# Window attention, feed-forward and causal rotary attention blocks over four sequences

A Trainium2 kernel in raw Bass, and a series of changes to it. Each change is traced through the code, then its result is given.

The kernel prepares weights once, then runs `feed_forward`, `attention_b` and a second `feed_forward` per sequence, with an all-engine barrier between blocks and semaphores inside them. In `attention_b` the Tensor engine forms each head's row scores in `row_scores`, the Vector engine takes their row maxima, and pairs of heads have those maxima transposed by `max_turn`, split into two fp16 parts by `max_hi` (Scalar) and `max_lo` (Vector), and sent by the sync queue into rows 64 and 65 of `qs`. `column_scores` then yields shifted scores, which the Scalar engine exponentiates into `pt`. Scalar and Vector write the fp16 part `ph`, Pool and Vector write the remainder `pl`, all in rings of `PR = 3` slots. `values` multiplies both parts by `va`, `turn` transposes the result, and the Vector engine normalises it and adds it to `X`.

## The inputs

The reference program's inputs, by name, type and shape:

~~~text
L0_attn_a_x: float32 [4, 512, 256]
L0_attn_a_qkv_w: float32 [16, 48]
L0_attn_a_conv_w0: float32 [8, 1, 3, 3]
L0_attn_a_conv_b0: float32 [8]
L0_attn_a_conv_w1: float32 [8, 1, 3, 3]
L0_attn_a_conv_b1: float32 [8]
L0_attn_a_proj_w: float32 [16, 16]
L0_attn_a_proj_b: float32 [16]
L0_attn_a_ln_w: float32 [16]
L0_attn_a_ln_b: float32 [16]
L0_attn_b_w_qkv: float32 [768, 256]
L0_attn_b_b_qkv: float32 [768]
L0_ffn_gate_W_packed: int32 [2048, 128]
L0_ffn_gate_scales: float32 [2048, 8]
L0_ffn_up_W_packed: int32 [2048, 128]
L0_ffn_up_scales: float32 [2048, 8]
L0_ffn_down_W_packed: int32 [256, 1024]
L0_ffn_down_scales: float32 [256, 64]
~~~

## The kernel

This version passes the check below. Parts that the changes do not touch are left out, as marked.

~~~python
from contextlib import ExitStack
import numpy as np
import concourse.bass as bass
from concourse import mybir
P = 128
B, ROWS, D = 4, 512, 256
RT = ROWS // P
KT = D // P
CH = 16
HCH = CH // 2
WIN = 8
HALVES = D // (WIN * CH)
WG = RT * HALVES
BLK = WIN * HCH
F = 2048
NCH = F // P
QB = 32
NH, HD = 16, 16
HG = P // HD
OW = 64
OUT = 2 * (HD + 1)
PR = 3
EPS = 1e-5
NEG = -1e30
X_EXP = 11
W_EXP = 12
I_EXP = -8
WB_EXP = 6
MAX_EXP = 8
C_ID, C_MQK, C_MKQ, C_COS, C_SIN = 0, 128, 256, 384, 896
C_BOTH = 1408
C_ALL = C_BOTH + OUT
QK_STRIP = {3: (0, 512), 2: (512, 384), 0: (896, 128), 1: (1024, 256)}
KQ_STRIP = {0: (0, 512), 1: (512, 384), 3: (896, 128), 2: (1024, 256)}
STRIPS = 1280
TAKEN = (1, 3, 3, 4)
MATRICES = ("gate", "up", "down")
SIGNALS = """
# ... lines 39 to 57 left out
def program(nc, x, a_qkv_blocks, a_shifted_blocks, a_proj_blocks, a_taps, a_conv_bias, a_proj_w, a_rows,
# ... lines 59 to 61 left out
    ALU = mybir.AluOpType
    ACT = mybir.ActivationFunctionType
    AX = mybir.AxisListType
    ctx = ExitStack()
    with ctx:
        def sb(name, shape, dt=f32):
            return ctx.enter_context(nc.sbuf_tensor(name, shape, dt))
        s = {}
        for name in SIGNALS:
            s[name] = ctx.enter_context(nc.semaphore(name))
# ... lines 72 to 130 left out
        banks = ctx.enter_context(nc.psum_tensor("banks", [P, 8, 512], f32))
        def bank(i, n=1):
            return banks[:, i:i + n, :].rearrange("p a b -> p (a b)")
        def chain(eng, sem):
            count = [0]
            def link(ins):
                count[0] += 1
                ins.then_inc(sem, 1)
                eng.wait_ge(sem, count[0])
            return link
        def ln_gather(dve, link):
            for j in range(RT):
                ins = nc.vector.bn_aggr(mv[:, j, :], stats[:, j, :])
            link(ins)
            nc.vector.tensor_scalar(veps[:], mv[:, :, 1], EPS, 2.0 ** (-2 * X_EXP), ALU.add, ALU.mult
                                    ).then_inc(s["var_ready"], 1)
        def ln_root(pool):
            pool.wait_ge(s["var_ready"], 1)
            nc.gpsimd.tensor_tensor(rstd[:], veps[:], half_neg[:, 0:RT], ALU.pow).then_inc(s["rstd_ready"], 1)
        def ln_apply(dve, src):
            dve.wait_ge(s["rstd_ready"], 1)
            for j in range(RT):
                nc.vector.tensor_scalar(xn[:, j, :], src[:, j, :], mv[:, j, 0:1], rstd[:, j:j + 1],
                                        ALU.subtract, ALU.mult).then_inc(s["xn_ready"], 1)
        def keep_clock(o, count):
            for _ in range(count):
                nc.tensor.matmul(o, w_hi[0][:, 0:P], w_hi[0][:, 0:ROWS], start=True, stop=True)
        def transpose_rows(pe, columns, wait_products):
            keep_clock(bank(0), wait_products)
            for j in range(RT):
                pe.wait_ge(s["xn_ready"], j + 1)
                for kt in range(KT):
                    ins = nc.tensor.transpose(bank(6 + kt)[:, j * P:(j + 1) * P], columns(xn[:, j, :], kt), ident)
            ins.then_inc(s["xt_ready"], 1)
            keep_clock(bank(0), 3)
# ... lines 166 to 179 left out
        R = 3
# ... lines 181 to 188 left out
        LAG = 2
# ... lines 190 to 199 left out
        def window_view(t, br, which=None):
            v = t[:, :, which, :] if which is not None else t.rearrange("p a b c -> p a (b c)")
            v = v.rearrange("p a (b c) -> p a b c", c=HCH)
            return v if br == 0 else v.rearrange("p a b c -> p b a c")
        A_STEPS = 16
# ... lines 205 to 220 left out
        def a_qk_products(pool, br, gs):
            q, k = (window_view(qkv[br], br, w) for w in range(2))
            for g in gs:
                if br:
                    pool.wait_ge(s["a_qk_summed"], g // 2 + 1)
                nc.gpsimd.tensor_tensor(
                    prod[:, g, :].rearrange("p (i j c) -> p i j c", i=WIN, j=WIN),
                    q[:, g].unsqueeze(2).broadcast_to([P, WIN, WIN, HCH]),
                    k[:, g].unsqueeze(1).broadcast_to([P, WIN, WIN, HCH]), ALU.mult
                ).then_inc(s["a_qk_ready"], 1)
        def a_av_products(eng, br, gs, ready):
            v = window_view(qkv[br], br, 2)
            for g in gs:
                if br:
                    eng.wait_ge(s["a_av_summed"], g // 2 + 1)
                (nc.gpsimd if ready == "a_av_ready" else nc.vector).tensor_tensor(
                    prod[:, g, :].rearrange("p (i c j) -> p i c j", i=WIN, j=WIN),
                    score[br][:, g].unsqueeze(2).broadcast_to([P, WIN, HCH, WIN]),
                    v[:, g].rearrange("p j c -> p c j").unsqueeze(1).broadcast_to([P, WIN, HCH, WIN]),
                    ALU.mult).then_inc(s[ready], 1)
# ... lines 241 to 365 left out
        def a_qk_sums(dve, link, br, n):
            dve.wait_ge(s["a_qk_ready"], WG * br + 2 * n + 2)
            nc.vector.tensor_reduce(score[br][:, 2 * n:2 * n + 2].rearrange("p g i j -> p (g i j)"),
                                    prod[:, 2 * n:2 * n + 2].rearrange("p g (s c) -> p (g s) c", c=HCH),
                                    AX.X, ALU.add).then_inc(s["a_qk_summed"], 1)
        def a_score_shift(dve, link, br):
            dve.wait_ge(s["a_qk_summed"], 4 * (br + 1))
            s64 = score[br][:].rearrange("p g i j -> p (g i) j")
            link(nc.vector.tensor_reduce(smx[:], s64, AX.X, ALU.max))
            nc.vector.tensor_tensor(s64, s64, smx[:].unsqueeze(2).broadcast_to([P, WG * WIN, WIN]),
                                    ALU.subtract).then_inc(s["a_score_shifted"], 1)
        def a_prob_sums(dve, link, br):
            dve.wait_ge(s["a_exp2_ready" if br else "a_exp_ready"], 1)
            r = rsum[br][:].rearrange("p g i -> p (g i)")
            link(nc.vector.tensor_reduce(r, score[br][:].rearrange("p g i j -> p (g i) j"), AX.X, ALU.add))
            link(nc.vector.reciprocal(r, r))
        def a_av_sums(dve, link, br, n):
            o = window_view(xbr[br], br)
            dve.wait_ge(s["a_av_ready"], 6 * br + (2, 3, 5, 6)[n])
            if n % 2:
                dve.wait_ge(s["a_av_own_ready"], 2 * br + n // 2 + 1)
            for g in (2 * n, 2 * n + 1):
                ins = nc.vector.tensor_reduce(
                    o[:, g], prod[:, g, :].rearrange("p (i c j) -> p i c j", c=HCH, j=WIN), AX.X, ALU.add)
            ins.then_inc(s["a_av_summed"], 1)
        def a_branch_end(dve, link, br):
            o = window_view(xbr[br], br)
            dve.wait_ge(s["a_av_summed"], 4 * (br + 1))
            link(nc.vector.tensor_tensor(o, o, rsum[br][:].unsqueeze(3).broadcast_to([P, WG, WIN, HCH]), ALU.mult))
            nc.vector.tensor_tensor(o, o, window_view(qkv[br], br, 3), ALU.add).then_inc(s["a_branch_ready"], 1)
        def a_vector(dve, link, stage, i):
            full = [P, RT * CH, CH]
# ... lines 398 to 479 left out
        CODES_AT = {(0, 0): 0, (0, 3): 1, (0, 10): 2}
        BITS_AT = {(0, 1): 0, (0, 4): 1, (0, 12): 2}
        VALUES_AT = {(0, 2): 0, (0, 8): 1, (1, 3): 2}
        SCALE_AT = {(0, 0): 0, (0, 3): 1, (0, 8): 2}
        HIGH_AT = {(0, 2): 0, (0, 8): 1, (1, 3): 2}
        LOW_AT = {(0, 3): 0, (0, 13): 1, (1, 5): 2}
# ... lines 486 to 516 left out
        def prepare(b):
            with nc.Block() as block:
# ... lines 519 to 534 left out
                    def attn_a(dst, src):
                        sp.dma_start(dst, src).then_inc(s["attn_a_weights_in"], 16)
                    def attn_b(dst, src):
                        sp.dma_start(dst, src).then_inc(s["attn_b_weights_in"], 16)
# ... lines 539 to 574 left out
                    def between(at):
                        if at in LOW_AT:
                            m = LOW_AT[at]
                            pool.wait_ge(s["weight_hi_ready"], m + 1)
                            nc.gpsimd.tensor_tensor(w_lo[m][:], wf, w_hi[m][:], ALU.subtract
                                                    ).then_inc(s["weight_lo_ready"], 1)
# ... lines 581 to 596 left out
                def _(act):
                    def between(at):
                        if at in SCALE_AT:
                            m = SCALE_AT[at]
                            act.wait_ge(s["scale_factor_ready"], 1)
                            act.wait_ge(s[MATRICES[m] + "_scale_in"], 16 if m < 2 else 16 * (F // D))
                            nc.scalar.activation(scale[m % 2], scale[m % 2], ACT.Copy, scale=rpow2[:, m:m + 1]
                                                 ).then_inc(s["scale_scaled"], 1)
                        if at in HIGH_AT:
                            m = HIGH_AT[at]
                            act.wait_ge(s["weight_f32_ready"], m + 1)
                            nc.scalar.activation(w_hi[m][:], wf, ACT.Copy).then_inc(s["weight_hi_ready"], 1)
# ... lines 609 to 622 left out
                def _(pe):
                    pe.wait_ge(s["conv_bias_ready"], 1)
                    pe.wait_ge(s["attn_a_weights_in"], 16 * 8)
                    nc.tensor.matmul(bank(0)[:, 0:CH], conv_bias_wide[:], proj[:], start=True, stop=True
                                     ).then_inc(s["conv_bias_projected"], 1)
                    pe.wait_ge(s["consts_in"], 16)
                    pe.wait_ge(s["blocks_ready"], 1)
                    for i in range(A_STEPS):
                        a_tensor(pe, 0, i)
                    pe.wait_ge(s["a_qkv_out"], WG)
                    for i in range(A_STEPS):
                        a_tensor(pe, 1, i)
                @block.vector
                def _(dve):
# ... lines 637 to 657 left out
                    link(nc.vector.tensor_tensor(bd1[:, 3], shifted[:, 0], shifted[:, 1], ALU.add))
                    nc.vector.tensor_tensor(bd1[:, 3], bd1[:, 3], shifted[:, 2], ALU.add
                                            ).then_inc(s["blocks_ready"], 1)
                    for i in range(1, A_STEPS):
                        a_vector(dve, link, 0, i)
                        weights_vector(dve, link, (0, i))
                    dve.wait_ge(s["conv_bias_projected"], 1)
                    link(nc.vector.tensor_tensor(pb_, pb_, bank(0)[:, 0:CH], ALU.add))
                    for rows, w, mean in ((bdp[:], WIN, centre[:]),
                                          (pb_.unsqueeze(1), 1, centre[:, 0:1])):
                        n = rows.shape[0]
                        link(nc.vector.tensor_reduce(mean, rows, AX.X, ALU.add))
                        link(nc.vector.tensor_scalar(mean, mean, -1.0 / CH, None, ALU.mult))
                        link(nc.vector.tensor_tensor(rows, rows, mean.unsqueeze(2).broadcast_to([n, w, CH]), ALU.add))
                    dve.wait_ge(s["consts_in"], 16)
                    nc.vector.tensor_copy(masks[:, 0, :], ident)
# ... lines 674 to 688 left out
        def feed_forward(b, stage, next_b):
            last = stage == 1
            side = next_b is not None
            with nc.Block() as block:
                @block.sync
                def _(sp):
                    if side:
                        a_sync(sp, stage, next_b, True)
                    if last:
                        sp.wait_ge(s["f_done"], RT)
                        sp.dma_start(out[bass.ds(b, 1)].rearrange("o (j p) w -> p (o j) w", p=P), xn
                                     ).then_inc(s["x_out_stored"], 16)
                        if not side:
                            sp.wait_ge(s["x_out_stored"], 16)
                @block.gpsimd
                def _(pool):
                    ln_root(pool)
                    for i in range(NCH):
                        pool.wait_ge(s["inter_hi_ready"], i + 1)
                        if i >= R:
                            pool.wait_ge(s["down_used"], i - R + 1)
                        nc.gpsimd.tensor_tensor(il[i % R], inter[i % R], ih[i % R], ALU.subtract
                                                ).then_inc(s["inter_lo_ready"], 1)
                        if side:
                            a_gpsimd(pool, stage, i)
# ... lines 714 to 718 left out
                    def square(i):
                        act.wait_ge(s["gate_ready"], i + 1)
                        if i >= 2:
                            act.wait_ge(s["cubic_ready"], i - 1)
                        nc.scalar.activation(sq[i % 2], bank(i % 2), ACT.Square, scale=c_sq[:, 0:1]
                                             ).then_inc(s["square_ready"], 1)
# ... lines 725 to 743 left out
                def _(pe):
                    transpose_rows(pe, lambda r, kt: r.rearrange("p (m k) -> p k m", k=KT)[:, kt],
                                   12 if stage == 0 else 6)
                    def hidden(m, i, o):
                        n = 0
                        for w, xx, ready in ((w_hi[m], xh, "xt_evacuated"), (w_lo[m], xh, None),
                                             (w_hi[m], xl, "xt_lo_ready")):
                            for kt in range(KT):
                                if i == m == 0 and ready:
                                    pe.wait_ge(s[ready], kt + 1)
                                c = kt * F + i * P
                                ins = nc.tensor.matmul(o, w[:, c:c + P], xx[:, kt, :],
                                                       start=n == 0, stop=n == 3 * KT - 1)
                                n += 1
                        return ins
                    def down(i):
                        c = i * D
                        pe.wait_ge(s["inter_hi_ready"], i + 1)
                        for n, (w, v) in enumerate(((w_hi[2], ih), (w_lo[2], ih), (w_hi[2], il))):
                            if n == 2:
                                pe.wait_ge(s["inter_lo_ready"], i + 1)
                            for ht in range(KT):
                                ins = nc.tensor.matmul(bank(4 + ht), w[:, c + ht * P:c + (ht + 1) * P], v[i % R],
                                                       start=i == 0 and n == 0, stop=i == NCH - 1 and n == 2)
                        ins.then_inc(s["down_used"], 1)
                    for i in range(NCH + LAG):
# ... lines 770 to 774 left out
                        if i >= LAG:
                            down(i - LAG)
                        if side and i < A_STEPS:
                            a_tensor(pe, stage, i)
                    pe.wait_ge(s["down_out"], 1)
# ... lines 780 to 786 left out
                def _(dve):
                    link = chain(dve, s["dve_chain"])
                    if stage == 0:
                        dve.wait_ge(s["a_back"], 16)
                        for j in range(RT):
                            nc.vector.tensor_tensor(X[:, j], xa[:, j], a_back[:, j], ALU.add
                                                    ).then_inc(s["x_taken"], 1)
                        for j in range(RT):
# ... lines 795 to 801 left out
                    for kt in range(KT):
                        dve.wait_ge(s["xt_evacuated"], kt + 1)
                        nc.vector.tensor_tensor(xl[:, kt, :], bank(6 + kt), xh[:, kt, :], ALU.subtract
                                                ).then_inc(s["xt_lo_ready"], 1)
                    def cubic(i):
                        dve.wait_ge(s["square_ready"], i + 1)
                        if i >= 2:
                            dve.wait_ge(s["tanh_ready"], i - 1)
                        nc.vector.scalar_tensor_tensor(cub[i % 2], sq[i % 2], 1.0, bank(i % 2), ALU.add, ALU.mult
                                                       ).then_inc(s["cubic_ready"], 1)
                    cubic(0)
                    for i in range(NCH):
                        dve.wait_ge(s["tanh_ready"], i + 1)
                        link(nc.vector.scalar_tensor_tensor(gl[i % 2], th[i % 2], 1.0, bank(i % 2),
                                                            ALU.add, ALU.mult))
                        dve.wait_ge(s["up_ready"], i + 1)
                        if i >= R:
# ... lines 819 to 830 left out
                    for j in range(RT):
                        dve.wait_ge(s["down_t_ready"], j + 1)
                        nc.vector.tensor_tensor((xn if last else X)[:, j], X[:, j], bank(j)[:, 0:D], ALU.add
                                                ).then_inc(s["f_done"], 1)
                        if stage == 0 and j:
                            dve.wait_ge(s["f_done"], j)
                            nc.vector.bn_stats(stats[:, j - 1, :], X[:, j - 1, :])
                    if stage == 0:
                        dve.wait_ge(s["f_done"], RT)
                        link(nc.vector.bn_stats(stats[:, RT - 1, :], X[:, RT - 1, :]))
            nc.all_engine_barrier(sems_to_clear=all_signals if stage == 0 or not side else stage_signals)
        arena_at[0] = 0
        qs = part([66, NH, ROWS], f16)
        ks = part([66, NH, ROWS], f16)
        heads_at = arena_at[0]
        qf = part([P, 4, ROWS])
        rsin = part([P, 4, ROWS])
        rh = part([P, 4, ROWS], f16)
        rl = part([P, 4, ROWS], f16)
        vf = part([P, RT, NH, HD])
        arena_at[0] = heads_at
        pt = [part([P, STRIPS]) for _ in range(PR)]
        ph = [part([P, STRIPS], f16) for _ in range(PR)]
        pl = [part([P, STRIPS], f16) for _ in range(PR)]
        ot = [row_memory[:, 2 * RT * D + n * ROWS:2 * RT * D + (n + 1) * ROWS] for n in range(2)]
        nmax = sb("nmax", [P, NH * RT])
        mxh = sb("mxh", [2 * RT, 2, 2, P], f16)
        rec = sb("rec", [P, RT, 2])
        osc = sb("osc", [P, RT, 2, HD])
        ring = 3
        steps = NH + 4
        LEAD = 4
        def act_strips(n):
            return 896 if n < NH - LEAD else 896
        def pool_strips(n):
            return 1152 if n < NH - LEAD else 896
        def max_bank(q):
            return bank(6 + q) if q < 2 else bank(2)[:, 256:]
        def score_base(n):
            return ring * (n % 2) if n < LEAD else 0
        def attention_b():
            with nc.Block() as block:
                @block.sync
                def _(sp):
                    sp.dma_start(ks[64:66], ring_rows).then_inc(s["b_max_row_in"], 16)
                    def spill_out(t):
                        g, which = divmod(t, 2)
                        for lo, src, ready in ((0, rh, "b_hi_ready"), (1, rl, "b_lo_ready")):
                            sp.wait_ge(s[ready], t + 1)
                            sp.dma_start(spill[which, HG * g:HG * g + HG, lo], src[:, t, :]
                                         ).then_inc(s[f"b_spilled{t}"], 16)
                    def stack(t):
                        g, which = divmod(t, 2)
                        heads = slice(HG * g, HG * g + HG)
                        sp.wait_ge(s[f"b_spilled{t}"], 32)
                        stacked = s[f"b_stacked{g}"]
                        both = spill[which, heads].rearrange("n l c r -> (l c) n r")
                        dst = (qs, ks)[which]
                        sp.dma_start(dst[0:2 * HD, heads, :], both).then_inc(stacked, 16)
                        if which:
                            sp.dma_start(dst[2 * HD:4 * HD, heads, :], both).then_inc(stacked, 16)
                        else:
                            for c, lo in ((2, 1), (3, 0)):
                                sp.dma_start(dst[HD * c:HD * c + HD, heads, :],
# ... lines 895 to 904 left out
                    for q in range(NH // 2):
# ... lines 906 to 908 left out
                        for lo in range(2):
                            sp.wait_ge(s["b_max_lo"] if lo else s["b_max_hi"], q + 1)
                            sp.dma_start(qs[64 + lo:65 + lo, 2 * q:2 * q + 2, :].rearrange(
                                "o n (t r) -> o (n t) r", r=P), mxh[:, q % 2, lo, :]).then_inc(max_in, 16)
                @block.gpsimd
                def _(pool):
                    ln_root(pool)
                    for t in range(4):
                        pool.wait_ge(s["b_hi_ready"], t + 1)
                        nc.gpsimd.tensor_tensor(rl[:, t, :], qf[:, t, :], rh[:, t, :], ALU.subtract
                                                ).then_inc(s["b_lo_ready"], 1)
                    pool.wait_ge(s["b_vhi_ready"], 1)
                    nc.gpsimd.tensor_tensor(va[:, :, :, HD:2 * HD], vf, va[:, :, :, 0:HD], ALU.subtract
                                            ).then_inc(s["b_vlo_ready"], 1)
                    for n in range(NH):
                        pool.wait_ge(s["b_phi_ready"], n + 1)
                        if n >= PR:
                            pool.wait_ge(s["b_av_done"], n - PR + 1)
                        pool.wait_ge(s["b_phi_end_ready"], n + 1)
                        nc.gpsimd.tensor_tensor(pl[n % PR][:, 0:pool_strips(n)], pt[n % PR][:, 0:pool_strips(n)],
                                                ph[n % PR][:, 0:pool_strips(n)], ALU.subtract
                                                ).then_inc(s["b_plo_ready"], 1)
                @block.scalar
                def _(act):
                    act.wait_ge(s["xt_ready"], 1)
                    for kt in range(KT):
                        nc.scalar.copy(xh[:, kt, :], bank(6 + kt)).then_inc(s["xt_evacuated"], 1)
                    for t in range(4):
                        act.wait_ge(s["b_rope_ready"], t + 1)
                        nc.scalar.copy(rh[:, t, :], qf[:, t, :]).then_inc(s["b_hi_ready"], 1)
                    act.wait_ge(s["b_v_out"], 1)
                    nc.scalar.copy(va[:, :, :, 0:HD], vf).then_inc(s["b_vhi_ready"], 1)
                    def max_hi(q):
                        act.wait_ge(s["b_max_t_ready"], q + 1)
                        if q >= 2:
                            act.wait_ge(s[f"b_max_in{q % 2}"], 32 * (q // 2))
                        nc.scalar.copy(mxh[:, q % 2, 0, :], max_bank(q)[0:2 * RT, 0:P]
                                       ).then_inc(s["b_max_hi"], 1)
                    max_hi(0)
                    max_hi(1)
                    for n in range(steps):
                        if n < NH:
                            act.wait_ge(s["b_kq_ready"], n + 1)
                            if n >= PR:
                                act.wait_ge(s["b_plo_ready"], n - PR + 1)
                                act.wait_ge(s["b_plo_end_ready"], n - PR + 1)
                            elif n == 0:
                                act.wait_ge(s["b_vlo_ready"], 1)
                                act.wait_ge(s["b_spilled3"], 32)
                            nc.scalar.activation(pt[n % PR], bank(3, 3)[:, 0:STRIPS], ACT.Exp,
                                                 scale=float(HD) ** -0.5).then_inc(s["b_exp_ready"], 1)
                            if n % 2 and (n + 1) // 2 + 1 < NH // 2:
                                max_hi((n + 1) // 2 + 1)
                            act.wait_ge(s["b_exp_ready"], n + 1)
                            if n >= PR:
                                act.wait_ge(s["b_av_done"], n - PR + 1)
                            nc.scalar.copy(ph[n % PR][:, 0:act_strips(n)], pt[n % PR][:, 0:act_strips(n)]
                                           ).then_inc(s["b_phi_ready"], 1)
                        if n % 2 == 0 and n >= 4:
                            p = (n - 4) // 2
                            act.wait_ge(s["b_av_done"], 2 * p + 2)
                            if p >= 2:
                                act.wait_ge(s["b_o_t_ready"], p - 1)
                            if p < NH // 2:
                                nc.scalar.copy(ot[p % 2], bank(6 + p % 2)).then_inc(s["b_o_out"], 1)
                @block.tensor
                def _(pe):
                    transpose_rows(pe, lambda r, kt: r[:, kt * P:(kt + 1) * P], 6)
                    def three(o, left, right, wait=False):
                        n = 0
                        for a, b_, ready in ((0, 0, "xt_evacuated"), (1, 0, None), (0, 1, "xt_lo_ready")):
                            for kt in range(KT):
                                if wait and ready:
                                    pe.wait_ge(s[ready], kt + 1)
                                ins = nc.tensor.matmul(o, left(a, kt), right(b_, kt),
                                                       start=n == 0, stop=n == 3 * KT - 1)
                                n += 1
                        return ins
                    for t in range(4):
                        g, which = divmod(t, 2)
# ... lines 989 to 999 left out
                    pe.wait_ge(s["b_rope_sum"], 8)
                    keep_clock(bank(0), 16)
                    pe.wait_ge(s["b_stacked0"], 16 * 5)
                    pe.wait_ge(s["b_rope_ready"], 4)
                    pe.wait_ge(s["b_max_row_in"], 16)
                    def row_scores(n):
                        if n == HG:
                            pe.wait_ge(s["b_stacked1"], 16 * 5)
                        S = bank(score_base(n), ring)
                        for k, (t, (o, w)) in enumerate(QK_STRIP.items()):
                            if n >= 1 and (n >= LEAD or n % 2 == 0 or n == 3):
                                pe.wait_ge(s["b_max_taken"], RT * (n - 1 if n >= LEAD else n - 2) + TAKEN[k])
                            if o >= 1024 and n >= LEAD + 2:
                                pe.wait_ge(s["b_max_lo"], n // 2)
                            nc.tensor.matmul(S[:, o:o + w], qs[0:64, n, t * P:(t + 1) * P], ks[0:64, n, 0:w],
                                             start=True, stop=False, skip_group_check=True)
                            ins = nc.tensor.matmul(S[:, o + w - P:o + w], masks[:, 0, :], masks[:, 1, :],
                                                   start=False, stop=True, skip_group_check=True)
                            if k in (0, 2, 3):
                                ins.then_inc(s["b_qk_ready"], 1)
                    def max_turn(q):
                        pe.wait_ge(s["b_max_scaled"], q + 1)
                        if q >= 3:
                            pe.wait_ge(s["b_max_lo"], q)
                        nc.tensor.transpose(max_bank(q)[0:2 * RT, 0:P],
                                            nmax[:, 2 * RT * q:2 * RT * (q + 1)], ident
                                            ).then_inc(s["b_max_t_ready"], 1)
                    def column_scores(n):
                        if n % 2 == 0:
                            pe.wait_ge(s[f"b_max_in{n // 2 % 2}"], 32 * (n // 4 + 1))
                        if n >= 1:
                            pe.wait_ge(s["b_exp_ready"], n)
                        else:
                            pe.wait_ge(s["b_max_taken"], RT * LEAD)
                        S = bank(3, 3)
                        for t, (o, w) in KQ_STRIP.items():
                            nc.tensor.matmul(S[:, o:o + w], ks[0:66, n, t * P:(t + 1) * P],
                                             qs[0:66, n, t * P:ROWS], start=True, stop=False,
                                             skip_group_check=True)
                            ins = nc.tensor.matmul(S[:, o:o + P], masks[:, 0, :], masks[:, 2, :],
                                                   start=False, stop=True, skip_group_check=True)
                        ins.then_inc(s["b_kq_ready"], 1)
                    def values(n):
                        p, r = divmod(n, 2)
                        if r == 0 and p < 2:
                            pe.wait_ge(s["b_max_lo"], p + 1)
                        if r == 0 and p >= 2:
                            pe.wait_ge(s["b_o_added"], p - 1)
                        pe.wait_ge(s["b_plo_ready"], n + 1)
                        pe.wait_ge(s["b_plo_end_ready"], n + 1)
                        for t in range(RT):
                            o, w = KQ_STRIP[t]
                            for x, part_ in enumerate((ph, pl)):
                                ins = nc.tensor.matmul(bank(6 + p % 2)[OW * r:OW * r + OW, t * P:ROWS],
                                                       va[:, t, n, :], part_[n % PR][:, o:o + w],
                                                       start=t == 0 and x == 0, stop=t == RT - 1 and x == 1,
                                                       skip_group_check=True)
                        ins.then_inc(s["b_av_done"], 1)
                    def turn(p):
                        pe.wait_ge(s["b_o_out"], p + 1)
                        for j in range(RT):
                            ins = nc.tensor.matmul(bank(6 + p % 2)[:, j * OUT:(j + 1) * OUT],
                                                   ot[p % 2][:, j * P:(j + 1) * P], both_parts,
                                                   start=True, stop=True)
                        ins.then_inc(s["b_o_t_ready"], 1)
                    row_scores(0)
                    row_scores(1)
                    row_scores(2)
                    pe.wait_ge(s["b_v_out"], 1)
                    max_turn(0)
                    row_scores(3)
                    max_turn(1)
                    pe.wait_ge(s["b_vlo_ready"], 1)
                    for n in range(steps):
                        if n % 2 == 0 and 2 <= n and n // 2 + 1 < NH // 2:
                            max_turn(n // 2 + 1)
                        if n % 2 and n + LEAD < NH:
                            row_scores(n + LEAD)
                        if n < NH:
                            column_scores(n)
                        if n % 2 == 0 and n + LEAD < NH:
                            row_scores(n + LEAD)
                        if n % 2 and n >= 5:
                            turn((n - 5) // 2)
                        if 0 <= n - 2 < NH:
                            values(n - 2)
                @block.vector
                def _(dve):
                    link = chain(dve, s["dve_chain"])
                    ln_gather(dve, link)
                    ln_apply(dve, X)
                    for kt in range(KT):
                        dve.wait_ge(s["xt_evacuated"], kt + 1)
                        nc.vector.tensor_tensor(xl[:, kt, :], bank(6 + kt), xh[:, kt, :], ALU.subtract
                                                ).then_inc(s["xt_lo_ready"], 1)
                    for t in range(4):
                        g, which = divmod(t, 2)
                        for swap, (dst, table) in enumerate(((qf, cos_t), (rsin, sin_t))):
                            dve.wait_ge(s["b_qk_projected"], 2 * t + swap + 1)
                            nc.vector.scalar_tensor_tensor(dst[:, t, :], bank(2 * (t % 3) + swap),
                                                           bqk[:, which, swap, g:g + 1], table, ALU.add, ALU.mult
                                                           ).then_inc(s["b_rope_sum"], 1)
                        dve.wait_ge(s["b_rope_sum"], 2 * t + 2)
                        nc.vector.tensor_tensor(qf[:, t, :], qf[:, t, :], rsin[:, t, :], ALU.add
                                                ).then_inc(s["b_rope_ready"], 1)
                    dve.wait_ge(s["b_v_ready"], 1)
                    for j in range(RT):
                        ins = nc.vector.scalar_tensor_tensor(
                            vf[:, j],
                            bank(6 + j // 2)[:, (j % 2) * D:(j % 2 + 1) * D].rearrange(
                                "p (n c) -> p n c", c=HD), 2.0 ** -(X_EXP + WB_EXP), bv[:], ALU.mult, ALU.add)
                    ins.then_inc(s["b_v_out"], 1)
                    def maxima(n):
                        for k, (t, (o, w)) in enumerate(QK_STRIP.items()):
                            if k != 2:
                                dve.wait_ge(s["b_qk_ready"], 3 * n + (1, 2, 2, 3)[k])
                            nc.vector.tensor_reduce(nmax[:, RT * n + t:RT * n + t + 1],
                                                    bank(score_base(n), ring)[:, o:o + w], AX.X, ALU.max,
                                                    negate=True).then_inc(s["b_max_taken"], 1)
                        if n % 2:
                            m = nmax[:, RT * (n - 1):RT * (n + 1)]
                            dve.wait_ge(s["b_max_taken"], RT * (n + 1))
                            nc.vector.tensor_scalar(m, m, 2.0 ** -MAX_EXP, None, ALU.mult
                                                    ).then_inc(s["b_max_scaled"], 1)
                    def max_lo(q):
                        dve.wait_ge(s["b_max_hi"], q + 1)
                        if q >= 2:
                            dve.wait_ge(s[f"b_max_in{q % 2}"], 32 * (q // 2))
                        nc.vector.tensor_tensor(mxh[:, q % 2, 1, :], max_bank(q)[0:2 * RT, 0:P],
                                                mxh[:, q % 2, 0, :], ALU.subtract).then_inc(s["b_max_lo"], 1)
                    def split(n):
                        if n >= NH:
                            return
                        dve.wait_ge(s["b_exp_ready"], n + 1)
                        if n >= PR:
                            dve.wait_ge(s["b_av_done"], n - PR + 1)
                        nc.vector.tensor_copy(ph[n % PR][:, act_strips(n):], pt[n % PR][:, act_strips(n):]
                                              ).then_inc(s["b_phi_end_ready"], 1)
                        dve.wait_ge(s["b_phi_end_ready"], n + 1)
                        nc.vector.tensor_tensor(pl[n % PR][:, pool_strips(n):], pt[n % PR][:, pool_strips(n):],
                                                ph[n % PR][:, pool_strips(n):], ALU.subtract
                                                ).then_inc(s["b_plo_end_ready"], 1)
                    def rows_out(n):
                        if n % 2 == 0 or n < 5:
                            return
                        p = (n - 5) // 2
                        dve.wait_ge(s["b_o_t_ready"], p + 1)
                        T = bank(6 + p % 2)[:, 0:RT * OUT].rearrange("p (j r c) -> p j r c", j=RT, r=2)
                        link(nc.vector.reciprocal(rec[:], T[:, :, :, HD]))
                        link(nc.vector.tensor_tensor(osc[:], T[:, :, :, 0:HD],
                                                     rec[:].unsqueeze(3).broadcast_to([P, RT, 2, HD]),
                                                     ALU.mult))
                        xo = X[:, :, 2 * HD * p:2 * HD * (p + 1)].rearrange("p j (r c) -> p j r c", c=HD)
                        nc.vector.tensor_tensor(xo, xo, osc[:], ALU.add).then_inc(s["b_o_added"], 1)
                        dve.wait_ge(s["b_o_added"], p + 1)
                    maxima(0)
                    maxima(1)
                    max_lo(0)
                    maxima(2)
                    maxima(3)
                    max_lo(1)
                    for n in range(steps):
                        if n + LEAD < NH:
                            maxima(n + LEAD)
                        if n + LEAD < NH:
                            split(n)
                            if n % 2 and (n + 1) // 2 + 1 < NH // 2:
                                max_lo((n + 1) // 2 + 1)
                            rows_out(n)
                        else:
                            rows_out(n)
                            split(n)
                    for j in range(RT):
                        ins = nc.vector.bn_stats(stats[:, j, :], X[:, j, :])
                    link(ins)
            nc.all_engine_barrier(sems_to_clear=stage_signals)
        prepare(0)
        with nc.Fori(0, B - 1) as b:
            feed_forward(None, 0, b + 1)
            attention_b()
            feed_forward(b, 1, b + 1)
        feed_forward(None, 0, None)
        attention_b()
        feed_forward(B - 1, 1, None)
def shape_constants():
    c = np.zeros((P, C_ALL), np.float32)
    i = np.arange(P)
    c[i, C_ID + i] = 1
    c[:, C_MQK:C_MQK + P] = np.where(i[None, :] > i[:, None], NEG, 0)
    c[:, C_MKQ:C_MKQ + P] = np.where(i[:, None] > i[None, :], NEG, 0)
    for r in range(2):
        n = np.arange(HD)
        c[OW * r + n, C_BOTH + r * (HD + 1) + n] = 1
        c[OW * r + HD + n, C_BOTH + r * (HD + 1) + n] = 1
# ... lines 1194 to 1199 left out
    c[:, C_SIN:C_SIN + ROWS] = np.sin(angle.astype(np.float64)).astype(np.float32) * sign * back
    return c
def kernel(**inputs):
    import concourse.bacc as bacc
# ... lines 1204 to 1238 left out
    aps = [nc.dram_tensor(f"in_{n}", v.shape, mybir.dt.from_np(v.dtype), kind="ExternalInput").ap()
           for n, v in arrays.items()]
    scratch = nc.dram_tensor("scratch", (CH, ROWS * CH), mybir.dt.float32, kind="Internal").ap()
    spill = nc.dram_tensor("spill", (2, NH, 2, HD, ROWS), mybir.dt.float16, kind="Internal").ap()
    out = nc.dram_tensor("out_dram", (B, ROWS, D), mybir.dt.float32, kind="ExternalOutput").ap()
    program(nc, *aps, scratch, spill, out)
    r = run_bass_kernel_spmd(nc, [{f"in_{n}": v for n, v in arrays.items()}], core_ids=[0])
    return r.results[0]["out_dram"]
~~~

## The check

Each version is built for the chip and then run in the instruction-level simulator with its race detector on. The run must end, and the outputs must be finite and agree with the reference within bounds. A version can fail by a data race (a PSUM bank conflict among them), a semaphore race, a deadlock, NaN or inf, wrong values, a read of memory that it has not written, or a refusal by the build. The simulator fills memory that was never written with NaN and refuses most reads of bytes that still belong to an earlier tile.

## Change 1, to the kernel above

~~~diff
--- before.py
+++ after.py
@@ -863,7 +863,7 @@
         def act_strips(n):
             return 896 if n < NH - LEAD else 896
         def pool_strips(n):
-            return 1152 if n < NH - LEAD else 896
+            return 1152 if n < NH - LEAD else 768
         def max_bank(q):
             return bank(6 + q) if q < 2 else bank(2)[:, 256:]
         def score_base(n):
@@ -947,6 +947,8 @@
                     max_hi(0)
                     max_hi(1)
                     for n in range(steps):
+                        if n % 2 == 0 and 2 <= n and n // 2 + 1 < NH // 2:
+                            max_hi(n // 2 + 1)
                         if n < NH:
                             act.wait_ge(s["b_kq_ready"], n + 1)
                             if n >= PR:
@@ -957,8 +959,6 @@
                                 act.wait_ge(s["b_spilled3"], 32)
                             nc.scalar.activation(pt[n % PR], bank(3, 3)[:, 0:STRIPS], ACT.Exp,
                                                  scale=float(HD) ** -0.5).then_inc(s["b_exp_ready"], 1)
-                            if n % 2 and (n + 1) // 2 + 1 < NH // 2:
-                                max_hi((n + 1) // 2 + 1)
                             act.wait_ge(s["b_exp_ready"], n + 1)
                             if n >= PR:
                                 act.wait_ge(s["b_av_done"], n - PR + 1)
@@ -1127,31 +1127,6 @@
                             dve.wait_ge(s[f"b_max_in{q % 2}"], 32 * (q // 2))
                         nc.vector.tensor_tensor(mxh[:, q % 2, 1, :], max_bank(q)[0:2 * RT, 0:P],
                                                 mxh[:, q % 2, 0, :], ALU.subtract).then_inc(s["b_max_lo"], 1)
-                    def split(n):
-                        if n >= NH:
-                            return
-                        dve.wait_ge(s["b_exp_ready"], n + 1)
-                        if n >= PR:
-                            dve.wait_ge(s["b_av_done"], n - PR + 1)
-                        nc.vector.tensor_copy(ph[n % PR][:, act_strips(n):], pt[n % PR][:, act_strips(n):]
-                                              ).then_inc(s["b_phi_end_ready"], 1)
-                        dve.wait_ge(s["b_phi_end_ready"], n + 1)
-                        nc.vector.tensor_tensor(pl[n % PR][:, pool_strips(n):], pt[n % PR][:, pool_strips(n):],
-                                                ph[n % PR][:, pool_strips(n):], ALU.subtract
-                                                ).then_inc(s["b_plo_end_ready"], 1)
-                    def rows_out(n):
-                        if n % 2 == 0 or n < 5:
-                            return
-                        p = (n - 5) // 2
-                        dve.wait_ge(s["b_o_t_ready"], p + 1)
-                        T = bank(6 + p % 2)[:, 0:RT * OUT].rearrange("p (j r c) -> p j r c", j=RT, r=2)
-                        link(nc.vector.reciprocal(rec[:], T[:, :, :, HD]))
-                        link(nc.vector.tensor_tensor(osc[:], T[:, :, :, 0:HD],
-                                                     rec[:].unsqueeze(3).broadcast_to([P, RT, 2, HD]),
-                                                     ALU.mult))
-                        xo = X[:, :, 2 * HD * p:2 * HD * (p + 1)].rearrange("p j (r c) -> p j r c", c=HD)
-                        nc.vector.tensor_tensor(xo, xo, osc[:], ALU.add).then_inc(s["b_o_added"], 1)
-                        dve.wait_ge(s["b_o_added"], p + 1)
                     maxima(0)
                     maxima(1)
                     max_lo(0)
@@ -1161,14 +1136,29 @@
                     for n in range(steps):
                         if n + LEAD < NH:
                             maxima(n + LEAD)
-                        if n + LEAD < NH:
-                            split(n)
-                            if n % 2 and (n + 1) // 2 + 1 < NH // 2:
-                                max_lo((n + 1) // 2 + 1)
-                            rows_out(n)
-                        else:
-                            rows_out(n)
-                            split(n)
+                        if n < NH:
+                            dve.wait_ge(s["b_exp_ready"], n + 1)
+                            if n >= PR:
+                                dve.wait_ge(s["b_av_done"], n - PR + 1)
+                            nc.vector.tensor_copy(ph[n % PR][:, act_strips(n):], pt[n % PR][:, act_strips(n):]
+                                                  ).then_inc(s["b_phi_end_ready"], 1)
+                            dve.wait_ge(s["b_phi_end_ready"], n + 1)
+                            nc.vector.tensor_tensor(pl[n % PR][:, pool_strips(n):], pt[n % PR][:, pool_strips(n):],
+                                                    ph[n % PR][:, pool_strips(n):], ALU.subtract
+                                                    ).then_inc(s["b_plo_end_ready"], 1)
+                        if n % 2 and n >= 5:
+                            p = (n - 5) // 2
+                            dve.wait_ge(s["b_o_t_ready"], p + 1)
+                            T = bank(6 + p % 2)[:, 0:RT * OUT].rearrange("p (j r c) -> p j r c", j=RT, r=2)
+                            link(nc.vector.reciprocal(rec[:], T[:, :, :, HD]))
+                            link(nc.vector.tensor_tensor(osc[:], T[:, :, :, 0:HD],
+                                                         rec[:].unsqueeze(3).broadcast_to([P, RT, 2, HD]),
+                                                         ALU.mult))
+                            xo = X[:, :, 2 * HD * p:2 * HD * (p + 1)].rearrange("p j (r c) -> p j r c", c=HD)
+                            nc.vector.tensor_tensor(xo, xo, osc[:], ALU.add).then_inc(s["b_o_added"], 1)
+                            dve.wait_ge(s["b_o_added"], p + 1)
+                        if n % 2 and (n + 1) // 2 + 1 < NH // 2:
+                            max_lo((n + 1) // 2 + 1)
                     for j in range(RT):
                         ins = nc.vector.bn_stats(stats[:, j, :], X[:, j, :])
                     link(ins)
~~~

The change lowers the late-head `pool_strips` to 768, moves `max_hi` to the start of even iterations, inlines `split` and `rows_out`, and puts `max_lo` after them. Two things are to be checked: whether every column of `ph` that the Vector subtraction into `pl` reads is written before that read, and whether each `max_lo` wait on `b_max_hi` can be met without a cycle through `rows_out`'s work.

For `n >= 12`, `act_strips(n)` stays 896 while `pool_strips(n)` is 768. The Scalar copy writes `ph` columns 0 to 896 and increments `b_phi_ready`; the Vector copy writes columns 896 on and increments `b_phi_end_ready`. The Vector subtraction reads `ph` from column 768, so columns 768 to 896 come from the Scalar engine. Before it the Vector queue waits for `b_exp_ready`, `b_av_done` and `b_phi_end_ready`. The exponential precedes the Scalar copy, and only Pool waits for `b_phi_ready`. At `n = 12`, in slot 0, nothing orders the read after the Scalar write, and the columns can still hold head 9.

In odd step n, `b_o_t_ready` comes from `turn` in Tensor step n. In front of it `row_scores(n + LEAD)` needs `max_lo` only up to Vector step n - 2, and `column_scores(n)` needs exponential n - 1. The `max_hi` that `max_lo` awaits opens Scalar step n + 1, fed by `max_turn` at the top of Tensor step n + 1. No cycle closes there.

The unordered read of `ph` at head 12 is a data race.

Verdict: it fails with a data race.

Result: the version failed with a data race.

~~~text
RaceCondition: Single-core race (core 0)
READ(arena) without proper synchronization with prior op WRITE(arena) which is Activation instruction #137, but this READ is only synchronized with Activation instructions through #136.
Prior Instruction I-1832 : ACT TensorCopy wait:S[b_av_done]>=10 out=[dt.float16@arena_set+24064:[[32768, 128], [1, 896]]] in=[dt.float32@arena_set+8192:[[16384, 128], [1, 896]]]  update:S[b_phi_ready]++1
Current Instruction I-2849 : DVE TensorTensor wait:S[b_phi_end_ready]>=13 out=[dt.float16@arena_set+28672:[[32768, 128], [1, 512]]] in=[dt.float32@arena_set+8960:[[16384, 128], [1, 512]], dt.float16@arena_set+24832:[[32768, 128], [1, 512]]] op=AluOpType.subtract  update:S[b_plo_end_ready]++1
~~~

## Change 2, to the kernel above

~~~diff
--- before.py
+++ after.py
@@ -861,9 +861,9 @@
         steps = NH + 4
         LEAD = 4
         def act_strips(n):
-            return 896 if n < NH - LEAD else 896
+            return 896 if n < NH - LEAD else 768
         def pool_strips(n):
-            return 1152 if n < NH - LEAD else 896
+            return 1152 if n < NH - LEAD else 768
         def max_bank(q):
             return bank(6 + q) if q < 2 else bank(2)[:, 256:]
         def score_base(n):
~~~

The change lowers both `act_strips` and `pool_strips` to 768 for the last `LEAD` heads, giving the Vector engine the columns from 768 on. Two things are to be checked: whether each subtraction into `pl` waits for the writer of every `ph` column it reads, and whether the columns 768 to 896 of a reused ring slot are released by their former users before the Vector engine writes them.

For `n >= 12` the Scalar copy writes `ph` columns 0 to 768, and the Vector copy writes 768 to 1280. Pool subtracts over 0 to 768 after waiting for `b_phi_ready` at `n + 1`, which is the Scalar copy. The Vector subtraction covers 768 to 1280, all written by the Vector copy just before it, and `dve.wait_ge(s["b_phi_end_ready"], n + 1)` stands between the two. Each subtraction waits for its one writer.

Head 12 reuses slot 0 from head 9, whose columns 768 to 896 were written by the Scalar copy and read by Pool and by `values(9)`. The Vector copy for head 12 waits for `b_av_done` at 10, so `values(9)` has ended. `values(9)` had waited for `b_plo_ready` at 10, and Pool's subtraction behind that count had waited for `b_phi_ready` at 10. The same chain frees `pl` columns 768 to 1152, which Pool wrote for head 9. Heads 13 and 14 follow with counts 11 and 12. Head 15 follows head 12, where the bounds already agree. The exponential into `pt` still waits for both remainder counts.

Verdict: it passes the check.

Result: the version passed the check.

## Change 3, to the kernel above

~~~diff
--- before.py
+++ after.py
@@ -1161,14 +1161,29 @@
                     for n in range(steps):
                         if n + LEAD < NH:
                             maxima(n + LEAD)
-                        if n + LEAD < NH:
-                            split(n)
-                            if n % 2 and (n + 1) // 2 + 1 < NH // 2:
-                                max_lo((n + 1) // 2 + 1)
-                            rows_out(n)
-                        else:
-                            rows_out(n)
-                            split(n)
+                        if n < NH:
+                            dve.wait_ge(s["b_exp_ready"], n + 1)
+                            if n >= PR:
+                                dve.wait_ge(s["b_av_done"], n - PR + 1)
+                            nc.vector.tensor_copy(ph[n % PR][:, act_strips(n):], pt[n % PR][:, act_strips(n):]
+                                                  ).then_inc(s["b_phi_end_ready"], 1)
+                            dve.wait_ge(s["b_phi_end_ready"], n + 1)
+                            nc.vector.tensor_tensor(pl[n % PR][:, pool_strips(n):], pt[n % PR][:, pool_strips(n):],
+                                                    ph[n % PR][:, pool_strips(n):], ALU.subtract
+                                                    ).then_inc(s["b_plo_end_ready"], 1)
+                        if n % 2 and n >= 5:
+                            p = (n - 5) // 2
+                            dve.wait_ge(s["b_o_t_ready"], p + 1)
+                            T = bank(6 + p % 2)[:, 0:RT * OUT].rearrange("p (j r c) -> p j r c", j=RT, r=2)
+                            link(nc.vector.reciprocal(rec[:], T[:, :, :, HD]))
+                            link(nc.vector.tensor_tensor(osc[:], T[:, :, :, 0:HD],
+                                                         rec[:].unsqueeze(3).broadcast_to([P, RT, 2, HD]),
+                                                         ALU.mult))
+                            xo = X[:, :, 2 * HD * p:2 * HD * (p + 1)].rearrange("p j (r c) -> p j r c", c=HD)
+                            nc.vector.tensor_tensor(xo, xo, osc[:], ALU.add).then_inc(s["b_o_added"], 1)
+                            dve.wait_ge(s["b_o_added"], p + 1)
+                        if n % 2 and (n + 1) // 2 + 1 < NH // 2:
+                            max_lo((n + 1) // 2 + 1)
                     for j in range(RT):
                         ins = nc.vector.bn_stats(stats[:, j, :], X[:, j, :])
                     link(ins)
~~~

The change writes the bodies of `split` and `rows_out` into the Vector loop, always in that order, and places `max_lo` after them. Two things are to be checked: whether the wait on `b_o_t_ready` that now precedes `max_lo` can be met without needing that `max_lo`'s `b_max_lo`, and whether in the last heads `values` and `turn` can proceed with the split ahead of the `b_o_added` increment.

In step 5 the Vector loop now waits for `b_o_t_ready` at 1 and then calls `max_lo(4)`, the fifth `b_max_lo` count. `turn(0)` stands in Tensor step 5 behind `row_scores(9)`, which asks for `b_max_lo` at 4, given in Vector step 3, and `column_scores(5)`, which asks for exponential 4. `turn(0)` waits for `b_o_out` at 1 from Scalar step 4. On the Tensor queue the fifth count is first asked for by `row_scores(10)` in Tensor step 6. `max_hi(4)` follows exponential 5 and needs `max_turn(4)`, which asks for four counts. Each later odd step shifts these numbers alike.

In step 13 the split waits for exponential 13, whose `column_scores(13)` precedes `turn(4)`, and for `b_av_done` at 11. `values(10)` supplies that, needing `b_o_added` at 4 from step 11. The row update then gives 5, first needed by `values(12)` in step 14. In step 15 the split needs `values(12)`, and count 6 is first needed by `values(14)` in step 16. Split and row update share no buffer, so their order moves no data.

Verdict: it passes the check.

Result: the version passed the check.

## Change 4, on top of change 3

~~~diff
--- before.py
+++ after.py
@@ -947,6 +947,8 @@
                     max_hi(0)
                     max_hi(1)
                     for n in range(steps):
+                        if n % 2 == 0 and 2 <= n and n // 2 + 1 < NH // 2:
+                            max_hi(n // 2 + 1)
                         if n < NH:
                             act.wait_ge(s["b_kq_ready"], n + 1)
                             if n >= PR:
@@ -957,8 +959,6 @@
                                 act.wait_ge(s["b_spilled3"], 32)
                             nc.scalar.activation(pt[n % PR], bank(3, 3)[:, 0:STRIPS], ACT.Exp,
                                                  scale=float(HD) ** -0.5).then_inc(s["b_exp_ready"], 1)
-                            if n % 2 and (n + 1) // 2 + 1 < NH // 2:
-                                max_hi((n + 1) // 2 + 1)
                             act.wait_ge(s["b_exp_ready"], n + 1)
                             if n >= PR:
                                 act.wait_ge(s["b_av_done"], n - PR + 1)
@@ -1127,31 +1127,6 @@
                             dve.wait_ge(s[f"b_max_in{q % 2}"], 32 * (q // 2))
                         nc.vector.tensor_tensor(mxh[:, q % 2, 1, :], max_bank(q)[0:2 * RT, 0:P],
                                                 mxh[:, q % 2, 0, :], ALU.subtract).then_inc(s["b_max_lo"], 1)
-                    def split(n):
-                        if n >= NH:
-                            return
-                        dve.wait_ge(s["b_exp_ready"], n + 1)
-                        if n >= PR:
-                            dve.wait_ge(s["b_av_done"], n - PR + 1)
-                        nc.vector.tensor_copy(ph[n % PR][:, act_strips(n):], pt[n % PR][:, act_strips(n):]
-                                              ).then_inc(s["b_phi_end_ready"], 1)
-                        dve.wait_ge(s["b_phi_end_ready"], n + 1)
-                        nc.vector.tensor_tensor(pl[n % PR][:, pool_strips(n):], pt[n % PR][:, pool_strips(n):],
-                                                ph[n % PR][:, pool_strips(n):], ALU.subtract
-                                                ).then_inc(s["b_plo_end_ready"], 1)
-                    def rows_out(n):
-                        if n % 2 == 0 or n < 5:
-                            return
-                        p = (n - 5) // 2
-                        dve.wait_ge(s["b_o_t_ready"], p + 1)
-                        T = bank(6 + p % 2)[:, 0:RT * OUT].rearrange("p (j r c) -> p j r c", j=RT, r=2)
-                        link(nc.vector.reciprocal(rec[:], T[:, :, :, HD]))
-                        link(nc.vector.tensor_tensor(osc[:], T[:, :, :, 0:HD],
-                                                     rec[:].unsqueeze(3).broadcast_to([P, RT, 2, HD]),
-                                                     ALU.mult))
-                        xo = X[:, :, 2 * HD * p:2 * HD * (p + 1)].rearrange("p j (r c) -> p j r c", c=HD)
-                        nc.vector.tensor_tensor(xo, xo, osc[:], ALU.add).then_inc(s["b_o_added"], 1)
-                        dve.wait_ge(s["b_o_added"], p + 1)
                     maxima(0)
                     maxima(1)
                     max_lo(0)
~~~

The change moves `max_hi` from after the exponential of odd iterations to the start of the following even ones, and deletes the unused `split` and `rows_out`. Two things are to be checked: whether `max_hi`'s wait on `b_max_t_ready` ahead of the exponential can be met without a cycle through `max_lo`, and whether the new condition calls `max_hi` once for each `q` from 2 to 7.

In step 6 the Scalar engine now runs `max_hi(4)` before exponential 6. It waits for `b_max_t_ready` at 5, from `max_turn(4)` at the top of Tensor step 6, ahead of `column_scores(6)`. `max_turn(4)` asks for `b_max_scaled` at 5, given by `maxima(9)` at the top of Vector step 5, and `b_max_lo` at 4, given by `max_lo(3)` in Vector step 3. `max_lo(4)` closes Vector step 5; in front of it stand waits for exponential 5 and `turn(0)`, both of step 5. It then needs `max_hi(4)`, and `row_scores(10)`, after `column_scores(6)` in Tensor step 6, needs `max_lo(4)`. Every edge leads to an earlier instruction, and other pairs shift all numbers alike.

Even steps 2, 4, 6, 8, 10 and 12 give `n // 2 + 1` from 2 to 7; step 14 gives 8 and is refused. With the two calls before the loop, `b_max_hi` ends at 8, one per pair. For `q` from 2 on, `max_turn(q + 1)` still waits for `max_lo(q)`, which waited for `max_hi(q)`, so `max_bank(q)` is read before it is rewritten. The deleted functions have no caller left.

Verdict: it passes the check.

Result: the version passed the check.

## Change 5, to the kernel above

~~~diff
--- before.py
+++ after.py
@@ -1079,6 +1079,8 @@
                             column_scores(n)
                         if n % 2 == 0 and n + LEAD < NH:
                             row_scores(n + LEAD)
+                        if NH - LEAD < n < NH + 2:
+                            keep_clock(bank(0), 3)
                         if n % 2 and n >= 5:
                             turn((n - 5) // 2)
                         if 0 <= n - 2 < NH:
~~~

The change issues three `keep_clock` matmuls into `bank(0)` in Tensor iterations 13 to 17 of `attention_b`. Two things are to be checked: whether the last `maxima` read of `bank(0)` is ordered before the first of these writes, and whether no later instruction of `attention_b` needs the data or written-bits of `bank(0)` that they replace.

`row_scores(n)` uses `bank(0, 3)` for heads from 4 on, and `maxima(15)` in Vector step 11 is the last reader of `bank(0)`. Its four reductions bring `b_max_taken` to 64. The scaling of pair 7 waits for that count before it increments `b_max_scaled` to 8. `max_turn(7)` in Tensor step 12 waits for `b_max_scaled` at 8, and the condition `NH - LEAD < n < NH + 2` first holds at step 13. Every read has ended before the first new write.

After step 12 the Tensor engine writes banks 3 to 5 in `column_scores` and banks 6 and 7 in `values` and `turn`. The Scalar and Vector engines read only those and columns 256 on of bank 2 for pair 7. Each new matmul writes 512 fp32 columns, exactly one bank, with `start=True`. The Trainium skill, page "PSUM — Partial Sum Buffer", states that such a start clears written-bits only in the bank of its output, so the banks that `values` writes keep theirs. `keep_clock` increments no semaphore, and the block ends in `nc.all_engine_barrier`. Nothing reads what it leaves.

Verdict: it passes the check.

Result: the version passed the check.

## Change 6, on top of change 5

~~~diff
--- before.py
+++ after.py
@@ -947,6 +947,8 @@
                     max_hi(0)
                     max_hi(1)
                     for n in range(steps):
+                        if n % 2 == 0 and 2 <= n and n // 2 + 1 < NH // 2:
+                            max_hi(n // 2 + 1)
                         if n < NH:
                             act.wait_ge(s["b_kq_ready"], n + 1)
                             if n >= PR:
@@ -957,8 +959,6 @@
                                 act.wait_ge(s["b_spilled3"], 32)
                             nc.scalar.activation(pt[n % PR], bank(3, 3)[:, 0:STRIPS], ACT.Exp,
                                                  scale=float(HD) ** -0.5).then_inc(s["b_exp_ready"], 1)
-                            if n % 2 and (n + 1) // 2 + 1 < NH // 2:
-                                max_hi((n + 1) // 2 + 1)
                             act.wait_ge(s["b_exp_ready"], n + 1)
                             if n >= PR:
                                 act.wait_ge(s["b_av_done"], n - PR + 1)
@@ -1165,12 +1165,12 @@
                             maxima(n + LEAD)
                         if n + LEAD < NH:
                             split(n)
-                            if n % 2 and (n + 1) // 2 + 1 < NH // 2:
-                                max_lo((n + 1) // 2 + 1)
                             rows_out(n)
                         else:
                             rows_out(n)
                             split(n)
+                        if n % 2 and (n + 1) // 2 + 1 < NH // 2:
+                            max_lo((n + 1) // 2 + 1)
                     for j in range(RT):
                         ins = nc.vector.bn_stats(stats[:, j, :], X[:, j, :])
                     link(ins)
~~~

The change moves `max_hi` to the start of even Scalar iterations and moves `max_lo` behind the branch that calls `split` and `rows_out`. Two things are to be checked: whether the waits on `b_max_hi`, `b_max_t_ready` and `b_o_t_ready` in their new order form no cycle across the Scalar, Tensor and Vector engines, and whether the two conditions still call `max_hi` and `max_lo` once per `q`.

In Vector step 7, `rows_out(7)` waits for `b_o_t_ready` at 2 and `max_lo(5)` follows. `turn(1)` stands in Tensor step 7 behind `row_scores(11)`, which asks for `b_max_lo` at 5 from Vector step 5, and `column_scores(7)`, which asks for exponential 6. It waits for `b_o_out` at 2 from Scalar step 6. `max_lo(5)` then needs `max_hi(5)` at the top of Scalar step 8, which needs `max_turn(5)` at the top of Tensor step 8. That asks for five `b_max_lo` counts and for `maxima(11)`, which opens Vector step 7. Only `values(5)` lies between `turn(1)` and `max_turn(5)`, and its remainders come from step 5. No edge returns to `max_lo(5)`, and the other pairs shift alike.

Even Scalar steps 2 to 12 call `max_hi` for 2 to 7; step 14 gives 8 and is refused. Odd Vector steps 1 to 11 call `max_lo` for 2 to 7; step 13 gives 8 and is refused, so the late branch gains no call. With the calls before the loops both counts end at 8, one per pair.

Verdict: it passes the check.

Result: the version passed the check.

## Change 7, on top of change 6

~~~diff
--- before.py
+++ after.py
@@ -1079,8 +1079,6 @@
                             column_scores(n)
                         if n % 2 == 0 and n + LEAD < NH:
                             row_scores(n + LEAD)
-                        if NH - LEAD < n < NH + 2:
-                            keep_clock(bank(0), 3)
                         if n % 2 and n >= 5:
                             turn((n - 5) // 2)
                         if 0 <= n - 2 < NH:
~~~

The change removes the `keep_clock` matmuls into `bank(0)` from Tensor iterations 13 to 17 of `attention_b`. Two things are to be checked: whether `turn` and `values` are ordered by their own semaphore waits without the removed matmuls, and whether no semaphore count or later read of `bank(0)` depends on those matmuls.

`turn(p)` waits for `b_o_out` at `p + 1`, which the Scalar copy into `ot[p % 2]` increments after reading `bank(6 + p % 2)`. `values(n)` waits for `b_plo_ready` and `b_plo_end_ready` at `n + 1`, and for an even head from pair 2 on also for `b_o_added` at `p - 1`. In step 13, `turn(4)` writes bank 6 after `b_o_out` reaches 5, while `values(11)` writes bank 7. `values(12)` returns to bank 6 in step 14 only after `b_o_added` reaches 5, when the Vector engine has read the output of `turn(4)`. None of these waits names anything that the removed matmuls produced.

`keep_clock` carries no `then_inc`, so every count stays the same. In `attention_b`, `bank(0)` is last written as scores by `row_scores(15)` in Tensor step 11 and last read by `maxima(15)` in Vector step 11. From step 13 on, exponentials read banks 3 to 5 and `rows_out` reads banks 6 and 7. The next block follows `nc.all_engine_barrier`, and its `transpose_rows` opens with `bank(0)` matmuls that use `start=True`.

Verdict: it passes the check.

Result: the version passed the check.

## Change 8, on top of change 4

~~~diff
--- before.py
+++ after.py
@@ -861,7 +861,7 @@
         steps = NH + 4
         LEAD = 4
         def act_strips(n):
-            return 896 if n < NH - LEAD else 896
+            return 896 if n < NH - LEAD else 1152
         def pool_strips(n):
             return 1152 if n < NH - LEAD else 896
         def max_bank(q):
~~~

The change raises `act_strips` to 1152 for the last `LEAD` heads and leaves `pool_strips` at 896 there. Two things are to be checked: whether the Scalar engine's write of `ph` columns 896 to 1152 in a reused slot follows the slot's former users, and whether the Vector subtraction into `pl[n % PR][:, pool_strips(n):]` waits for the writer of every `ph` column it reads.

For `n >= 12` the Scalar copy now writes `ph` columns 0 to 1152. Head 12 takes slot 0 from head 9, where columns 896 to 1152 were written by the Vector copy and read by Pool and by `values(9)`. The Scalar copy waits for `b_av_done` at 10. `values(9)` had itself waited for `b_plo_ready` and `b_plo_end_ready` at 10, so the slot's former users are finished.

The Vector copy now writes only `ph` from column 1152, and `pool_strips(12)` is 896, so the Vector subtraction reads `ph` from column 896. Columns 896 to 1152 of that read belong to the Scalar copy. The Vector queue waits for `b_exp_ready` at 13, an increment of the exponential in front of that copy, for `b_av_done` at 10, and for `b_phi_end_ready` at 13, which is its own copy. Only Pool waits for `b_phi_ready`.

Once the exponential is done, Scalar and Vector proceed side by side, and the subtraction can read head 9's values in these 256 columns. The read at head 12 is a data race.

Verdict: it fails with a data race.

Result: the version failed with a data race.

~~~text
RaceCondition: Single-core race (core 0)
READ(arena) without proper synchronization with prior op WRITE(arena) which is Activation instruction #137, but this READ is only synchronized with Activation instructions through #136.
Prior Instruction I-1832 : ACT TensorCopy wait:S[b_av_done]>=10 out=[dt.float16@arena_set+24064:[[32768, 128], [1, 1152]]] in=[dt.float32@arena_set+8192:[[16384, 128], [1, 1152]]]  update:S[b_phi_ready]++1
Current Instruction I-2849 : DVE TensorTensor wait:S[b_phi_end_ready]>=13 out=[dt.float16@arena_set+28800:[[32768, 128], [1, 384]]] in=[dt.float32@arena_set+9088:[[16384, 128], [1, 384]], dt.float16@arena_set+24960:[[32768, 128], [1, 384]]] op=AluOpType.subtract  update:S[b_plo_end_ready]++1
~~~
